# A change to a kernel

A Trainium2 kernel in raw Bass for eight cores. Each change is traced through the code before it is run; then its result is given, and at the end why.

## The inputs

From the reference program:

~~~python
kernel_name = 'mk_sandwich_d1_jaxref_1024_47e4a7'
def setup_inputs(seed: int = 0):
    np.random.seed(seed)
    _w = jnp.asarray
    def _L0_attn_setup():
        import jax, jax.numpy as jnp
        import numpy as np
        DIM = 1024
        HEADS = 16
        DIM_HEAD = 64
        B, S = (4, 2048)
        key = jax.random.key(seed)
        ks = jax.random.split(key, 6)
        sd = 1.0 / np.sqrt(DIM)
        return {'latents': jax.random.normal(ks[0], (B, S, DIM), dtype=jnp.float32), 'ln_gamma': jnp.ones((DIM,), dtype=jnp.float32), 'ln_beta': jnp.zeros((DIM,), dtype=jnp.float32), 'Wq': jax.random.normal(ks[1], (DIM, HEADS * DIM_HEAD), dtype=jnp.float32) * sd, 'Wk': jax.random.normal(ks[2], (DIM, HEADS * DIM_HEAD), dtype=jnp.float32) * sd, 'Wv': jax.random.normal(ks[3], (DIM, HEADS * DIM_HEAD), dtype=jnp.float32) * sd, 'Wo': jax.random.normal(ks[4], (HEADS * DIM_HEAD, DIM), dtype=jnp.float32) * sd}
    _L0_attn_in = _L0_attn_setup()
    def _L0_ffn_setup():
        import jax, jax.numpy as jnp
        import numpy as np
        DIM = 1024
        def _reference_tuple_inner(x, W_r, W_k, W_v, mu_r, mu_k):
            B, T, C = x.shape
            x_prev = jnp.concatenate([jnp.zeros((B, 1, C), x.dtype), x[:, :-1, :]], axis=1)
            xr = mu_r * x + (1.0 - mu_r) * x_prev
            xk = mu_k * x + (1.0 - mu_k) * x_prev
            r = jax.nn.sigmoid(jnp.einsum('btc,dc->btd', xr, W_r))
            k = jnp.einsum('btc,dc->btd', xk, W_k)
            k_act = jnp.square(jax.nn.relu(k))
            out = r * jnp.einsum('btc,dc->btd', k_act, W_v)
            new_state = x[:, -1, :]
            return (out, new_state)
        key = jax.random.key(seed)
        ks = jax.random.split(key, 6)
        B, T, C = (8, 2048, DIM)
        x = jax.random.normal(ks[0], (B, T, C), dtype=jnp.float32)
        s = 1.0 / np.sqrt(C)
        W_r = jax.random.uniform(ks[1], (C, C), jnp.float32, -s, s)
        W_k = jax.random.uniform(ks[2], (C, C), jnp.float32, -s, s)
        W_v = jax.random.uniform(ks[3], (C, C), jnp.float32, -s, s)
        mu_r = jax.random.uniform(ks[4], (C,), jnp.float32)
        mu_k = jax.random.uniform(ks[5], (C,), jnp.float32)
        return {'x': x, 'W_r': W_r, 'W_k': W_k, 'W_v': W_v, 'mu_r': mu_r, 'mu_k': mu_k}
    _L0_ffn_in = _L0_ffn_setup()
    _d = {
        "L0_attn_latents": _L0_attn_in["latents"],
        "L0_attn_ln_gamma": _L0_attn_in["ln_gamma"],
        "L0_attn_ln_beta": _L0_attn_in["ln_beta"],
        "L0_attn_Wq": _L0_attn_in["Wq"],
        "L0_attn_Wk": _L0_attn_in["Wk"],
        "L0_attn_Wv": _L0_attn_in["Wv"],
        "L0_attn_Wo": _L0_attn_in["Wo"],
        "L0_ffn_W_r": _L0_ffn_in["W_r"],
        "L0_ffn_W_k": _L0_ffn_in["W_k"],
        "L0_ffn_W_v": _L0_ffn_in["W_v"],
        "L0_ffn_mu_r": _L0_ffn_in["mu_r"],
        "L0_ffn_mu_k": _L0_ffn_in["mu_k"],
    }
    _x0 = _d["L0_attn_latents"]
    _d["L0_attn_latents"] = jax.random.normal(jax.random.fold_in(jax.random.key(seed), 1), (8, 4096, 1024), dtype=_x0.dtype)
    del _x0
    return _d
~~~

## The kernel

This version passes the check below. Parts that the changes do not touch are left out, as marked.

~~~python
import itertools
import numpy as np
from contextlib import ExitStack
import concourse.bass as bass
import concourse.mybir as mybir
from concourse.bass_utils import run_bass_kernel_spmd
F32 = mybir.dt.float32
BF16 = mybir.dt.bfloat16
AF = mybir.ActivationFunctionType
ALU = mybir.AluOpType
AX = mybir.AxisListType
EPS = 1e-5
def build_nc(S=4096, D=1024, H=16, dh=64):
    CT = D // 128
    NT = S // 128
    QC = S // 512
    KT = S // 128
    NP = H // 2
    EC = D // 512
    NPAIR = QC * NP
# ... lines 21 to 24 left out
    x_h = nc.dram_tensor("x", [S, D], F32, kind="ExternalInput").ap()
# ... lines 26 to 35 left out
    wb_h = {n: nc.dram_tensor(n + "_b", [D, D], BF16, kind="Internal").ap()
            for n in ("wo", "wrt", "wkt", "wvt")}
    x1_h = nc.dram_tensor("x1_h", [S, D], F32, kind="Internal").ap()
    with ExitStack() as top:
        E = top.enter_context
        def sem(name):
            return E(nc.semaphore(name))
        def sems(name, n):
            return [E(nc.semaphore(name + str(i))) for i in range(n)]
        d_const = sem("d_const")
        d_x = sems("d_x", 4)
        d_win = {n: sem("d_" + n) for n in ("wk", "wq", "wv")}
        d_wb = sem("d_wb")
        d_kqs = sems("d_kqs", NP)
# ... lines 50 to 55 stand in the diff
        d_out = sems("d_out", 2)
        s_ident = sem("s_ident")
        s_stat = sem("s_stat")
# ... lines 59 to 77 left out
        s_exp = sem("s_exp")
        s_av1 = sem("s_av1")
        s_av = sem("s_av")
        s_oev = sem("s_oev")
        s_bct = sem("s_bct")
        s_rec = sem("s_rec")
# ... lines 84 to 89 stand in the diff
        s_x1 = sem("s_x1")
        s_var2 = sem("s_var2")
        s_rs2 = sem("s_rs2")
        s_xn = sem("s_xn")
        s_mix = sem("s_mix")
        s_kact = sem("s_kact")
        s_var3 = sem("s_var3")
# ... lines 97 to 99 left out
        P = E(ExitStack()).enter_context
        ident_sb = P(nc.sbuf_tensor("ident_sb", [128, 128], BF16))
# ... lines 102 to 108 left out
        st_sb = [P(nc.sbuf_tensor(f"st{i}", [128, 12], F32)) for i in range(2)]
        mv_sb = [P(nc.sbuf_tensor(f"mv{i}", [128, 2], F32)) for i in range(2)]
        rs_sb = [P(nc.sbuf_tensor(f"rs{i}", [128, 1], F32)) for i in range(2)]
        mv1_sb = [P(nc.sbuf_tensor(f"mv1_{i}", [128, 2], F32)) for i in range(2)]
        rs1_sb = [P(nc.sbuf_tensor(f"rs1_{i}", [128, 1], F32)) for i in range(2)]
        mv2_sb = [P(nc.sbuf_tensor(f"mv2_{i}", [128, 2], F32)) for i in range(2)]
# ... lines 115 to 123 stand in the diff
        rec_sb = P(nc.sbuf_tensor("rec_sb", [32, 32], F32))
        bc_sb = P(nc.sbuf_tensor("bc_sb", [64, 1024], F32))
        at_sb = P(nc.sbuf_tensor("at_sb", [128, 2 * NP * 512], BF16))
        start = ExitStack()
        A = start.enter_context
# ... lines 129 to 132 left out
        betr_sb = A(nc.sbuf_tensor("betr_sb", [128, CT * 128], BF16))
        bqk_sb = A(nc.sbuf_tensor("bqk_sb", [128, 2 * NP], F32))
        bvb_sb = A(nc.sbuf_tensor("bvb_sb", [128, D], F32))
        w_sb = {n: A(nc.sbuf_tensor(n + "_sb", [128, CT * D], BF16)) for n in ("wk", "wq", "wv")}
        x_sb = A(nc.sbuf_tensor("x_sb", [128, 4 * D], F32))
        xa_sb = A(nc.sbuf_tensor("xa_sb", [128, 4 * D], BF16))
        xT_sb = A(nc.sbuf_tensor("xT_sb", [128, 2 * CT * 512], BF16))
# ... lines 140 to 147 left out
        ps_pj = A(nc.psum_tensor("ps_pj", [128, 2048], F32))
        ps_t = [A(nc.psum_tensor(f"ps_t{i}", [128, 1024], BF16)) for i in range(2)]
        ps_f = A(nc.psum_tensor("ps_f", [128, 512], F32))
        ps_n = A(nc.psum_tensor("ps_n", [128, 512], F32))
        start.close()
        wr_sb = P(nc.sbuf_tensor("wr_sb", [128, 2 * CT * D], BF16))
        xnT_sb = P(nc.sbuf_tensor("xnT_sb", [128, CT * 514], BF16))
        xrT_sb = P(nc.sbuf_tensor("xrT_sb", [128, CT * 512], BF16))
        xkT_sb = P(nc.sbuf_tensor("xkT_sb", [128, CT * 512], BF16))
        dm_sb = P(nc.sbuf_tensor("dm_sb", [128, 2 * 512], BF16))
        kact_sb = P(nc.sbuf_tensor("kact_sb", [128, CT * 512], BF16))
        k1_sb = P(nc.sbuf_tensor("k1_sb", [128, 2 * 512], BF16))
        rt_sb = P(nc.sbuf_tensor("rt_sb", [128, 4 * D], BF16))
        orow_sb = P(nc.sbuf_tensor("orow_sb", [128, 2 * D], F32))
        grow_sb = P(nc.sbuf_tensor("grow_sb", [128, 2 * D], F32))
# ... lines 163 to 168 stand in the diff
        alias.close()
        ps_bg = P(nc.psum_tensor("ps_bg", [128, 1024], F32))
        ps_o = P(nc.psum_tensor("ps_o", [128, 1024], F32))
        def landed(n, ring, size=16):
            return size * (n // ring + 1)
        def exp_n(idx, kt):
            return idx * KT + kt + 1
        UNITS = 3 * NP
        NUNIT = QC * UNITS
        TAIL = ([("o", j) for j in range(4)] + [("v", 0), ("v", 1)] + [("t", j) for j in range(4)]
                + [("v", 2), ("v", 3)] + [("r", j) for j in range(4)] + [("k", j) for j in range(4)])
        FIRST = dict(zip(TAIL, (12, 26, 40, 54, 68, 82, 97, 100, 103, 106, 108, 122, 136, 150, 164, 178,
                                192, 206, 220, 234)))
        WIDTH = 11
# ... lines 183 to 194 stand in the diff
            for (kind, j), first in FIRST.items():
                if kind == "t" and k == first:
                    found += [(kind, j, c) for c in range(CT)]
                elif kind != "t" and first <= k < first + WIDTH:
# ... lines 199 to 208 left out
        halves_at = {n: [] for n in range(KT + 3)}
        for j in range(KT):
            halves_at[first_half(j)].append((j, False))
# ... lines 212 to 217 stand in the diff
            for i in range(NT):
                if i >= 4:
                    e.wait_ge(s_xa, i - 3)
                e.dma_start(out=x_sb[:, i % 4 * D:(i % 4 + 1) * D],
                            in_=x_h[i * 128:(i + 1) * 128, :]).then_inc(d_x[i % 4], 16)
            def kv_load(idx):
                qc, pj, sl = idx // NP, idx % NP, idx % 2
                if idx >= 2:
                    e.wait_ge(s_av, idx - 1)
                e.dma_start(out=q_sb[:, sl * 512:(sl + 1) * 512],
                            in_=qt_h[pj * 128:(pj + 1) * 128, qc * 512:(qc + 1) * 512]).then_inc(d_kv[sl], 16)
                e.dma_start(out=kT_sb[:, sl * S:(sl + 1) * S],
                            in_=kt_h[pj * 128:(pj + 1) * 128, :]).then_inc(d_kv[sl], 16)
                e.dma_start(out=v_sb[:, sl * KT * VW:(sl + 1) * KT * VW], in_=v_h[pj]).then_inc(d_kv[sl], 16)
            def w_load(name, slot):
# ... lines 233 to 245 stand in the diff
                            in_=x1_h[t * 128:(t + 1) * 128, :]).then_inc(d_x1c[t % 2], 16)
            for o in range(NP):
                e.wait_ge(d_kqs[o], 16 * 2 * QC)
            for s in range(2):
                e.wait_ge(d_vs[s], 16 * (QC // 2))
            kv_load(0)
            for idx in range(NPAIR):
                qc, pj = idx // NP, idx % NP
                ch = qc - 1
# ... lines 255 to 270 left out
                if pj == 3 and ch >= 1:
                    x1c_load(4 * (ch - 1) + 2)
                    x1c_load(4 * (ch - 1) + 3)
                if pj == 5 and ch >= 0:
                    if ch >= 1:
                        bg_done(e, "v", ch - 1, 3)
                    w_load("wkt", 1)
                if pj == 7:
                    if ch >= 0:
                        bg_done(e, "r", ch, 3)
                    else:
# ... lines 282 to 307 stand in the diff
            e.memset(identf_sb[:], 1.0).then_inc(s_ident, 1)
            e.wait_ge(s_ident, 1)
            e.affine_select(ident_sb[:], identf_sb[:], [[-1, 128]], ALU.is_equal, 0.0, base=0,
# ... lines 311 to 317 left out
            def rstd(t, mv, rs, scale, eps, ready, done):
# ... lines 319 to 321 left out
                e.tensor_tensor(rs[t % 2][:], rs[t % 2][:], mhalf_sb[:], ALU.pow).then_inc(done, 1)
# ... lines 323 to 329 left out
            for n in range(QC):
                for u in range(UNITS):
# ... lines 332 to 343 left out
                    e.tensor_tensor(sq_sb[:, o * 512:(o + 1) * 512], kq_sb[:, o * 512:(o + 1) * 512],
                                    kq_sb[:, o * 512:(o + 1) * 512], ALU.mult).then_inc(s_sq, 1)
            e.wait_ge(s_prod, 1)
            e.tensor_tensor(root_sb[:], prod_sb[:], phalf_sb[:], ALU.pow).then_inc(s_root, 1)
# ... lines 348 to 358 stand in the diff
                rstd(t, mv2_sb, rs2_sb, 1.0, EPS, s_var2, s_rs2)
            def rstd3(t):
                rstd(t, mv3_sb, rs3_sb, 1.0, 4 * EPS, s_var3, s_rs3)
            for qc in range(1, QC):
                ch = qc - 1
                for k in range(NK):
                    if due("o", k, 1) is not None:
                        rstd1(4 * ch + due("o", k, 1))
                    if due("o", k, 5) is not None:
                        rstd2(4 * ch + due("o", k, 5))
                        x1_store(4 * ch + due("o", k, 5))
# ... lines 370 to 386 stand in the diff
            e.memset(mhalf_sb[:], -0.5)
            e.memset(phalf_sb[:], 0.5)
            e.memset(ps_n[:], 0.0)
            e.memset(stage_sb[64:96, :], 1.0)
# ... lines 391 to 405 stand in the diff
                    e.wait_ge(s_tr, t - 3)
                o = t % 4 * D
                e.tensor_scalar(xa_sb[:, o:o + D], x_sb[:, o:o + D], mv_sb[t % 2][:, 0:1], rs_sb[t % 2][:],
                                ALU.subtract, ALU.mult).then_inc(s_xa, 1)
            def take_tile(t):
                e.wait_ge(s_tr, t + 1)
                xo = t // 4 % 2 * CT * 512
                e.tensor_copy(xT_sb[:, xo:xo + CT * 512].rearrange("p (c s) -> p c s", s=512)
# ... lines 414 to 432 left out
            for n in range(QC):
                for u in range(UNITS):
                    unit, o = n * UNITS + u, u % NP
                    bank = ps_pj[:, unit % 4 * 512:(unit % 4 + 1) * 512]
# ... lines 437 to 441 left out
                    if n == 0 and u == 2 * NP:
                        for ec in range(EC):
                            e.wait_ge(s_fold_mm, 3 + ec)
                            e.tensor_copy(bvb_sb[:, ec * 512:(ec + 1) * 512], ps_f[:]).then_inc(s_fold, 1)
# ... lines 446 to 455 left out
                    else:
                        it, ec = o // EC, o % EC
                        if o == 0 and n >= 2:
                            e.wait_ge(d_vs[n % 2], landed(n - 2, 2))
                        vo = n % 2 * NP * 4 * VW
                        e.tensor_tensor(
# ... lines 462 to 465 left out
                            ALU.add).then_inc(s_pjv, 1)
# ... lines 467 to 486 left out
            for half in range(2):
                e.tensor_scalar(spread_sb[:, half * 4:(half + 1) * 4], ident_sb[:, 0:128:32],
                                root_sb[:, half:half + 1], -0.125, ALU.mult, ALU.mult).then_inc(s_spread, 1)
            e.wait_ge(s_bias_mm, 1)
            e.tensor_copy(bias_sb[:], ps_f[:, 0:NP]).then_inc(s_bias, 1)
            def pair_out(idx):
                if idx >= 1:
                    e.wait_ge(s_at, idx)
                e.wait_ge(s_av, idx + 1)
                e.tensor_copy(stage_sb[0:65, :], ps_o[0:65, :]).then_inc(s_oev, 1)
# ... lines 497 to 506 left out
            def pair_back(half):
                e.transpose(bc_sb[half * 32:(half + 1) * 32, :], turn_sb[:])
            def pair_norm(idx, r2):
                ao = (idx // NP % 2 * NP + idx % NP) * 512
                if r2 == 0:
                    e.drain()
                mult = e.tensor_tensor(at_sb[r2 * 64:(r2 + 1) * 64, ao:ao + 512], stage_sb[0:64, r2 * 512:(r2 + 1) * 512],
# ... lines 514 to 541 stand in the diff
                cols = xnT_sb[:].rearrange("p (c s) -> p c s", s=514)
                if ch == 0:
                    e.memset(cols[:, :, 1:2], 0.0)
                else:
                    e.tensor_copy(cols[:, :, 1:2], cols[:, :, 513:514])
                e.drain()
            def mix(c):
# ... lines 549 to 551 left out
                e.tensor_sub(dm, xnT_sb[:, a:a + 512], xnT_sb[:, b:b + 512])
                e.drain()
                e.scalar_tensor_tensor(xrT_sb[:, c * 512:(c + 1) * 512], dm, mur_sb[:, c:c + 1],
                                       xnT_sb[:, b:b + 512], ALU.mult, ALU.add)
# ... lines 556 to 568 stand in the diff
                e.tensor_copy(orow_sb[:, t % 2 * D:(t % 2 + 1) * D], ps_bg[:]).then_inc(s_bgfree, 1)
            def take_t(t):
                bg_done(e, "t", t // 4, t % 4)
                g = t % 4
                e.tensor_copy(xnT_sb[:].rearrange("p (c s) -> p c s", s=514)[:, :, 2 + g * 128:2 + (g + 1) * 128],
                              ps_tb[:].rearrange("p (c s) -> p c s", s=128)).then_inc(s_bgfree, 1)
            def take_k(ch, j):
                bg_done(e, "k", ch, j)
                if ch or j:
                    e.wait_ge(s_kact, 4 * ch + j)
                e.tensor_scalar_max(k1_sb[:], ps_bg[:], 0.0).then_inc(s_bgfree, 1)
            def square_k(j):
                e.drain()
                e.tensor_mul(kact_sb[:, j * 1024:(j + 1) * 1024], k1_sb[:], k1_sb[:]).then_inc(s_kact, 1)
            def take_v(t):
# ... lines 584 to 591 stand in the diff
                    take_o(t0 + due("o", k, 1))
                if ch >= 1 and due("v", k, 1) is not None:
                    take_v(t1 + due("v", k, 1))
                if due("k", k, 1) is not None:
                    take_k(ch, due("k", k, 1))
                if k == FIRST["t", 0]:
                    seam(ch)
                if due("t", k, 1) is not None:
                    take_t(t0 + due("t", k, 1))
# ... lines 601 to 632 left out
            pair_out(NPAIR - 1)
            pair_turn()
            pair_wide()
            pair_back(0)
# ... lines 637 to 669 stand in the diff
                    unit, o = n * UNITS + u, u % NP
                    if u < 2 * NP:
                        e.wait_ge(s_pjv, unit + 1)
# ... lines 673 to 680 left out
            def tanh(t):
                ch, j = t // 4, t % 4
                bg_done(e, "r", ch, j)
                if j == 0 and ch >= 1:
                    bg_done(e, "v", ch - 1, 3)
                    e.wait_ge(s_var3, 4 * ch)
                e.activation(rt_sb[:, j * D:(j + 1) * D], ps_bg[:], AF.Tanh, scale=0.5).then_inc(s_bgfree, 1)
            for qc in range(QC):
                for k in range(NK):
                    kt, idx = k % KT, qc * NP + k // KT
                    e.wait_ge(s_sct, exp_n(idx, kt))
                    if idx == 0 and kt == 0:
                        e.wait_ge(s_bias, 1)
                    bp, eo = kt % 2 * 1024, (idx * KT + kt) % RING * 1024
                    e.activation(exp_sb[:, eo:eo + 1024], ps_sc[:, bp:bp + 1024], AF.Exp,
# ... lines 696 to 703 stand in the diff
                if t >= 2:
                    e.wait_ge(s_trv, t - 1)
                for c in range(CT):
                    xo = t % 4 * D + c * 128
                    mm = e.transpose(ps_t[t % 2][:, c * 128:(c + 1) * 128], xa_sb[:, xo:xo + 128], ident_sb[:])
                mm.then_inc(s_tr, 1)
# ... lines 710 to 722 left out
            for n in range(QC):
                xo = n % 2 * CT * 512
                for u in range(UNITS):
                    unit, o = n * UNITS + u, u % NP
                    name = ("wk", "wq", "wv")[u // NP]
                    if n == 0 and u in (0, NP):
                        e.wait_ge(d_win[name], 16 * CT)
                        for j in range(NP):
                            for c in range(CT):
                                mm = e.matmul(ps_f[:, u + j:u + j + 1],
                                              w_sb[name][:, c * D + j * 128:c * D + (j + 1) * 128],
                                              betb_sb[:, c:c + 1], start=(c == 0), stop=(c == CT - 1))
                        mm.then_inc(s_fold_mm, 1)
                        e.wait_ge(s_fold, (u // NP + 1) * CT)
                    if n == 0 and u == 2 * NP:
                        e.wait_ge(d_win[name], 16 * CT)
                        for ec in range(EC):
                            if ec:
                                e.wait_ge(s_fold, 2 * CT + ec)
                            for c in range(CT):
                                mm = e.matmul(ps_f[:], betr_sb[:, c * 128:(c + 1) * 128],
                                              w_sb[name][:, c * D + ec * 512:c * D + (ec + 1) * 512],
                                              start=(c == 0), stop=(c == CT - 1))
                            mm.then_inc(s_fold_mm, 1)
                        e.wait_ge(s_fold, 3 * CT + EC)
# ... lines 748 to 755 left out
                    bank = ps_pj[:, unit % 4 * 512:(unit % 4 + 1) * 512]
                    for c in range(CT):
                        if u < 2 * NP:
                            mm = e.matmul(bank, w_sb[name][:, c * D + o * 128:c * D + (o + 1) * 128],
                                          xT_sb[:, xo + c * 512:xo + (c + 1) * 512],
                                          start=(c == 0), stop=(c == CT - 1))
                        else:
                            it, ec = o // EC, o % EC
                            mm = e.matmul(bank, xT_sb[:, xo + c * 512 + it * 128:xo + c * 512 + (it + 1) * 128],
                                          w_sb[name][:, c * D + ec * 512:c * D + (ec + 1) * 512],
                                          start=(c == 0), stop=(c == CT - 1))
                    mm.then_inc(s_pj, 1)
            e.wait_ge(s_spread, 2)
            e.matmul(ps_f[:, 0:NP], onesf_sb[:], spread_sb[:], start=True, stop=True).then_inc(s_bias_mm, 1)
            def av_half(idx, kt, second):
                n = idx * KT + kt
                if not second:
                    e.wait_ge(s_exp, exp_n(idx, kt))
                    if kt == 0 and idx >= 1:
                        e.wait_ge(s_oev, idx)
# ... lines 776 to 778 left out
                for half in range(2):
# ... lines 780 to 783 left out
                    mm = e.matmul(ps_o[0:65, r2 * 512:(r2 + 1) * 512], v_sb[lo:lo + 64, vo:vo + 65],
                                  exp_sb[lo:lo + 64, eo:eo + 512], start=(kt == 0 and not second),
                                  stop=(kt == KT - 1 and second))
                if not second:
                    mm.then_inc(s_av1, 1)
                elif kt == KT - 1:
                    mm.then_inc(s_av, 1)
            def row_wait(kind, ch, j):
                n = number[kind, ch, j]
                if n >= 1:
                    e.wait_ge(s_bgfree, n)
                if kind == "o" and j == 0:
                    e.wait_ge(s_at, NP * (ch + 1))
                    e.wait_ge(d_w[0], 16 * (2 * ch + 1))
                if kind == "r" and j == 0:
                    e.wait_ge(s_mix, CT * (ch + 1))
                    e.wait_ge(d_w[0], 16 * (2 * ch + 2))
                if kind == "k" and j == 0:
                    e.wait_ge(d_w[1], 16 * (2 * ch + 1))
                if kind == "v" and j == 0:
                    e.wait_ge(s_kact, 4 * (ch + 1))
                    if ch < QC - 1:
                        e.wait_ge(d_w[1], 16 * (2 * ch + 2))
                    else:
                        e.wait_ge(d_w[0], 16 * (2 * ch + 3))
                if kind == "t":
                    e.wait_ge(s_xn, 4 * ch + j + 1)
            def row_slot(kind, ch, j, i):
                if i == 0:
                    row_wait(kind, ch, j)
                if kind == "t":
                    mm = e.transpose(ps_tb[:, i * 128:(i + 1) * 128], xn_sb[:, j * D + i * 128:j * D + (i + 1) * 128],
                                     ident_sb[:])
                    if i == CT - 1:
                        mm.then_inc(s_bgmm, 1)
                    return
                if i == CT:
                    e.wait_ge(s_bghalf, halves[kind, ch, j] + 1)
                c = i % CT
                slot = 1 if kind == "k" or (kind == "v" and ch < QC - 1) else 0
                wo = (slot * CT + c) * D
                for half in range(2):
                    lo, bank = half * 64, half if i < CT else 1 - half
                    if kind == "o":
                        ao = (ch % 2 * NP + c) * 512 + j * 128
                        rows = at_sb[lo:lo + 64, ao:ao + 128]
                    elif kind == "r":
                        rows = xrT_sb[lo:lo + 64, c * 512 + j * 128:c * 512 + (j + 1) * 128]
                    else:
                        rows = kact_sb[lo:lo + 64, c * 512 + j * 128:c * 512 + (j + 1) * 128]
                    out = ps_bg[:, bank * 512:(bank + 1) * 512]
                    if kind == "k":
                        w = wr_sb[lo:lo + 64, wo + (2 * j + bank) * 128:wo + (2 * j + bank + 1) * 128]
                        mm = e.matmul(out, w, xkT_sb[lo:lo + 64, c * 512:(c + 1) * 512],
                                      start=(i == 0), stop=(i == 2 * CT - 1))
                    else:
                        mm = e.matmul(out, rows, wr_sb[lo:lo + 64, wo + bank * 512:wo + (bank + 1) * 512],
                                      start=(i == 0), stop=(i == 2 * CT - 1))
                if i == CT - 1:
                    mm.then_inc(s_bghalf, 1)
                if i == 2 * CT - 1:
                    mm.then_inc(s_bgmm, 1)
            e.wait_ge(s_bias, 1)
            for qc in range(QC):
                for k in range(NK):
# ... lines 849 to 851 left out
                    if n >= 2:
                        e.wait_ge(s_exp, n - 1)
                    if kt == 0:
                        e.wait_ge(d_kv[sl], landed(idx, 2, 48))
                    bp = kt % 2 * 1024
                    for r2 in range(2):
                        lo = r2 * 64
                        mm = e.matmul(ps_sc[:, bp + r2 * 512:bp + (r2 + 1) * 512],
                                      kT_sb[lo:lo + 64, sl * S + kt * 128:sl * S + (kt + 1) * 128],
                                      q_sb[lo:lo + 64, sl * 512:(sl + 1) * 512], start=True, stop=True)
                    mm.then_inc(s_sct, 1)
                    slots = slots_at(k) if qc >= 1 else []
                    slots = [(kind, chunk_of(qc, kind), j, i) for kind, j, i in slots if chunk_of(qc, kind) >= 0]
                    ready = [(idx - 1, j, second) for j, second in halves_at.get(kt + KT, []) if idx >= 1]
                    ready += [(idx, j, second) for j, second in halves_at[kt]]
                    for half in ready[:2]:
                        av_half(*half)
                    for slot in slots:
                        row_slot(*slot)
                    for half in ready[2:]:
                        av_half(*half)
# ... lines 873 to 884 stand in the diff
        block.scalar(scalar_prog)
        block.tensor(tensor_prog)
    return nc
def _prep_inputs(L0_attn_latents, L0_attn_ln_gamma, L0_attn_ln_beta, L0_attn_Wq,
                 L0_attn_Wk, L0_attn_Wv, L0_attn_Wo, L0_ffn_W_r, L0_ffn_W_k,
                 L0_ffn_W_v, L0_ffn_mu_r, L0_ffn_mu_k):
    D = np.asarray(L0_attn_Wq).shape[0]
    CT = D // 128
# ... lines 893 to 904 left out
def kernel(**inputs):
    x, com = _prep_inputs(**inputs)
    B, S, D = x.shape
# ... lines 908 to 911 left out
~~~

## The check

Each version is built for the chip and then run in the instruction-level simulator with its race detector on. The run must end, and the outputs must be finite and agree with the reference within bounds. A version can fail by a data race, a semaphore race, a deadlock, NaN or inf, wrong values, a read of memory that it has not written, or a refusal by the build. The simulator fills memory that was never written with NaN and refuses most reads of bytes that still belong to an earlier tile.

## Change 1, to the kernel above

~~~diff
--- before.py
+++ after.py
@@ -50,6 +50,9 @@
         d_vs = sems("d_vs", 2)
         d_kv = sems("d_kv", 2)
         d_w = sems("d_w", 2)
+        d_w3 = sem("d_w3")
+        d_xre = sem("d_xre")
+        d_x1e = sem("d_x1e")
         d_xr = sems("d_xr", 3)
         d_x1s = sems("d_x1s", 3)
         d_x1c = sems("d_x1c", 2)
@@ -84,6 +87,12 @@
         s_at = sem("s_at")
         s_bgmm = sem("s_bgmm")
         s_bghalf = sem("s_bghalf")
+        s_end = sem("s_end")
+        s_endfree = sems("s_endfree", 4)
+        s_orow = sem("s_orow")
+        s_seam = sem("s_seam")
+        s_xnT = sem("s_xnT")
+        s_relu = sem("s_relu")
         s_bgfree = sem("s_bgfree")
         s_var1 = sem("s_var1")
         s_rs1 = sem("s_rs1")
@@ -115,9 +124,19 @@
         rs2_sb = [P(nc.sbuf_tensor(f"rs2_{i}", [128, 1], F32)) for i in range(2)]
         mv3_sb = [P(nc.sbuf_tensor(f"mv3_{i}", [128, 2], F32)) for i in range(2)]
         rs3_sb = [P(nc.sbuf_tensor(f"rs3_{i}", [128, 1], F32)) for i in range(2)]
+        alias = ExitStack()
+        e4_sb = alias.enter_context(nc.sbuf_tensor("e4_sb", [128, 4 * D], F32))
+        alias.close()
         kT_sb = P(nc.sbuf_tensor("kT_sb", [128, 2 * S], BF16))
+        alias = ExitStack()
+        w3_sb = alias.enter_context(nc.sbuf_tensor("w3_sb", [128, CT * D], BF16))
+        alias.close()
         v_sb = P(nc.sbuf_tensor("v_sb", [128, 2 * KT * VW], BF16))
         q_sb = P(nc.sbuf_tensor("q_sb", [128, 2 * 512], BF16))
+        alias = ExitStack()
+        gx_sb = alias.enter_context(nc.sbuf_tensor("gx_sb", [128, 2 * D], F32))
+        x1e_sb = alias.enter_context(nc.sbuf_tensor("x1e_sb", [128, D], F32))
+        alias.close()
         exp_sb = P(nc.sbuf_tensor("exp_sb", [128, RING * 1024], BF16))
         stage_sb = P(nc.sbuf_tensor("stage_sb", [128, 1024], F32))
         turn_sb = P(nc.sbuf_tensor("turn_sb", [32, 1024], F32))
@@ -163,6 +182,9 @@
         x1_sb = P(nc.sbuf_tensor("x1_sb", [128, 3 * D], F32))
         x1c_sb = P(nc.sbuf_tensor("x1c_sb", [128, 2 * D], F32))
         xn_sb = P(nc.sbuf_tensor("xn_sb", [128, 4 * D], BF16))
+        alias = ExitStack()
+        ps_te = alias.enter_context(nc.psum_tensor("ps_te", [128, 8192], BF16))
+        alias.close()
         ps_sc = P(nc.psum_tensor("ps_sc", [128, 2048], F32))
         alias = ExitStack()
         ps_tb = alias.enter_context(nc.psum_tensor("ps_tb", [128, 1024], BF16))
@@ -183,12 +205,10 @@
         def chunk_of(qc, kind):
             return qc - 2 if kind == "v" else qc - 1
         number = {}
-        for qc in range(1, QC + 1):
+        for qc in range(1, QC):
             for kind, j in TAIL:
                 if chunk_of(qc, kind) >= 0:
                     number[kind, chunk_of(qc, kind), j] = len(number)
-        for j in range(4):
-            number["v", QC - 1, j] = len(number)
         halves = {b: i for i, b in enumerate(b for b in number if b[0] != "t")}
         def slots_at(k):
             found = []
@@ -212,6 +232,30 @@
             halves_at[first_half(j + 1) if j + 1 < KT else KT + 2].append((j, True))
         for n in halves_at:
             halves_at[n].sort()
+        C = QC - 1
+        END = ([("o", C, j) for j in range(4)] + [("v", C - 1, j) for j in range(4)] + [("t", C, j) for j in range(4)]
+               + [("r", C, j) for j in range(4)] + [("k", C, j) for j in range(4)] + [("v", C, j) for j in range(4)])
+        ended = {b: i for i, b in enumerate(END)}
+        def end_banks(n):
+            return (ps_bg[:], ps_sc[:, 0:1024], ps_sc[:, 1024:2048], ps_o[:])[n % 4]
+        def end_turned(n):
+            bank = (4, 0, 2, 6)[n % 4]
+            return ps_te[:, bank * 1024:(bank + 1) * 1024]
+        def x1_at(t):
+            return x1e_sb[:] if t == NT - 1 else x1_sb[:, t % 3 * D:(t % 3 + 1) * D]
+        def x1_came(e, t):
+            if t == NT - 1:
+                e.wait_ge(d_xre, 16)
+            else:
+                e.wait_ge(d_xr[t % 3], landed(t, 3))
+        def gated_at(t):
+            if t >= 4 * C:
+                return e4_sb[:, t % 4 * D:(t % 4 + 1) * D]
+            if t >= 4 * C - 2:
+                return gx_sb[:, t % 2 * D:(t % 2 + 1) * D]
+            return grow_sb[:, t % 2 * D:(t % 2 + 1) * D]
+        def end_done(e, kind, ch, j):
+            e.wait_ge(s_end, ended[kind, ch, j] + 1)
         def bg_done(e, kind, ch, j):
             e.wait_ge(s_bgmm, number[kind, ch, j] + 1)
         def sync_prog(e):
@@ -233,13 +277,18 @@
                 e.dma_start(out=wr_sb[:, slot * CT * D:(slot + 1) * CT * D].rearrange("p (c d) -> p c d", d=D),
                             in_=wb_h[name].rearrange("(c p) d -> p c d", p=128)).then_inc(d_w[slot], 16)
             def x_load(t):
-                if t >= 3:
+                if t == NT - 1:
+                    e.wait_ge(s_av, NPAIR)
+                elif t >= 3:
                     e.wait_ge(d_x1s[t % 3], landed(t - 3, 3))
                     e.wait_ge(s_xn, t - 2)
-                e.dma_start(out=x1_sb[:, t % 3 * D:(t % 3 + 1) * D],
-                            in_=x_h[t * 128:(t + 1) * 128, :]).then_inc(d_xr[t % 3], 16)
+                e.dma_start(out=x1_at(t),
+                            in_=x_h[t * 128:(t + 1) * 128, :]).then_inc(d_xre if t == NT - 1 else d_xr[t % 3], 16)
             def x1c_load(t):
-                e.wait_ge(d_x1s[t % 3], landed(t, 3))
+                if t == NT - 1:
+                    e.wait_ge(d_x1e, 16)
+                else:
+                    e.wait_ge(d_x1s[t % 3], landed(t, 3))
                 if t >= 2:
                     e.wait_ge(s_out, t - 1)
                 e.dma_start(out=x1c_sb[:, t % 2 * D:(t % 2 + 1) * D],
@@ -282,26 +331,22 @@
                         e.wait_ge(s_bias, 1)
                         e.wait_ge(d_wb, 4 * CT * 16)
                     w_load("wo", 0)
-            ch = QC - 1
-            bg_done(e, "k", ch - 1, 3)
+            for it in range(3):
+                x_load(4 * C + it)
+            bg_done(e, "k", C - 1, 3)
             w_load("wvt", 1)
-            for it in range(3):
-                x_load(4 * ch + it)
-            x1c_load(4 * (ch - 1))
-            x1c_load(4 * (ch - 1) + 1)
-            x_load(4 * ch + 3)
-            bg_done(e, "o", ch, 3)
+            e.wait_ge(s_av, NPAIR)
+            e.dma_start(out=w3_sb[:].rearrange("p (c d) -> p c d", d=D),
+                        in_=wb_h["wkt"].rearrange("(c p) d -> p c d", p=128)).then_inc(d_w3, 16)
+            x_load(4 * C + 3)
+            x1c_load(4 * (C - 1))
+            x1c_load(4 * (C - 1) + 1)
+            end_done(e, "o", C, 3)
             w_load("wrt", 0)
-            x1c_load(4 * (ch - 1) + 2)
-            x1c_load(4 * (ch - 1) + 3)
-            bg_done(e, "v", ch - 1, 3)
-            w_load("wkt", 1)
-            x1c_load(4 * ch)
-            x1c_load(4 * ch + 1)
-            bg_done(e, "r", ch, 3)
-            w_load("wvt", 0)
-            x1c_load(4 * ch + 2)
-            x1c_load(4 * ch + 3)
+            x1c_load(4 * (C - 1) + 2)
+            x1c_load(4 * (C - 1) + 3)
+            for it in range(4):
+                x1c_load(4 * C + it)
             for s in range(2):
                 e.wait_ge(d_out[s], 16 * (NT // 2))
         def gpsimd_prog(e):
@@ -348,11 +393,11 @@
             def x1_store(t):
                 e.wait_ge(s_x1, t + 1)
                 e.dma_start(out=x1_h[t * 128:(t + 1) * 128, :],
-                            in_=x1_sb[:, t % 3 * D:(t % 3 + 1) * D]).then_inc(d_x1s[t % 3], 16)
+                            in_=x1_at(t)).then_inc(d_x1e if t == NT - 1 else d_x1s[t % 3], 16)
             def out_store(t):
                 e.wait_ge(s_out, t + 1)
                 e.dma_start(out=out_h[t * 128:(t + 1) * 128, :],
-                            in_=grow_sb[:, t % 2 * D:(t % 2 + 1) * D]).then_inc(d_out[t % 2], 16)
+                            in_=gated_at(t)).then_inc(d_out[t % 2], 16)
             def rstd1(t):
                 rstd(t, mv1_sb, rs1_sb, 1.0, EPS, s_var1, s_rs1)
             def rstd2(t):
@@ -370,17 +415,32 @@
                     if ch >= 1 and due("v", k, 2) is not None:
                         rstd3(4 * (ch - 1) + due("v", k, 2))
                         out_store(4 * (ch - 1) + due("v", k, 2))
-            ch = QC - 1
-            for j in range(4):
-                rstd1(4 * ch + j)
-                rstd2(4 * ch + j)
-                x1_store(4 * ch + j)
-            for j in range(4):
-                rstd3(4 * (ch - 1) + j)
-                out_store(4 * (ch - 1) + j)
-            for j in range(4):
-                rstd3(4 * ch + j)
-                out_store(4 * ch + j)
+            a, b = 4 * (C - 1), 4 * C
+            rstd1(b)
+            rstd1(b + 1)
+            rstd2(b)
+            x1_store(b)
+            rstd1(b + 2)
+            rstd2(b + 1)
+            x1_store(b + 1)
+            rstd1(b + 3)
+            rstd2(b + 2)
+            x1_store(b + 2)
+            rstd2(b + 3)
+            x1_store(b + 3)
+            for t in (a, a + 2):
+                rstd3(t)
+                rstd3(t + 1)
+                out_store(t)
+                out_store(t + 1)
+            rstd3(b)
+            rstd3(b + 1)
+            out_store(b)
+            rstd3(b + 2)
+            out_store(b + 1)
+            rstd3(b + 3)
+            out_store(b + 2)
+            out_store(b + 3)
         def vector_prog(e):
             e.memset(onesb_sb[:], 1.0)
             e.memset(onesf_sb[:], 1.0)
@@ -391,15 +451,15 @@
             e.memset(vst_sb[:], 1.0).then_inc(s_vones, 1)
             e.drain()
             turn = itertools.count()
-            def stats(src, off, mv, done):
+            def stats(src, mv, done):
                 st = st_sb[next(turn) % 2]
                 for half in range(EC):
-                    e.bn_stats(st[:, half * 6:half * 6 + 6], src[:, off + half * 512:off + (half + 1) * 512])
+                    e.bn_stats(st[:, half * 6:half * 6 + 6], src[:, half * 512:(half + 1) * 512])
                 e.drain()
                 e.bn_aggr(mv[:], st[:, 0:6 * EC]).then_inc(done, 1)
             def x_stats(t):
                 e.wait_ge(d_x[t % 4], landed(t, 4))
-                stats(x_sb, t % 4 * D, mv_sb[t % 2], s_stat)
+                stats(x_sb[:, t % 4 * D:(t % 4 + 1) * D], mv_sb[t % 2], s_stat)
             def x_apply(t):
                 e.wait_ge(s_rstd, t + 1)
                 if t >= 4:
@@ -514,28 +574,29 @@
                                        bc_sb[:, r2 * 512:(r2 + 1) * 512], ALU.mult)
                 if r2 == 1:
                     mult.then_inc(s_at, 1)
+            def orow_at(t):
+                if t >= 4 * C:
+                    return e4_sb[:, t % 4 * D:(t % 4 + 1) * D]
+                return orow_sb[:, t % 2 * D:(t % 2 + 1) * D]
             def residual1(t):
-                oo, xo = t % 2 * D, t % 3 * D
                 e.wait_ge(s_rs1, t + 1)
-                e.tensor_scalar(orow_sb[:, oo:oo + D], orow_sb[:, oo:oo + D], mv1_sb[t % 2][:, 0:1],
+                e.tensor_scalar(orow_at(t), orow_at(t), mv1_sb[t % 2][:, 0:1],
                                 rs1_sb[t % 2][:], ALU.subtract, ALU.mult)
                 e.drain()
-                e.wait_ge(d_xr[t % 3], landed(t, 3))
-                e.tensor_tensor(x1_sb[:, xo:xo + D], x1_sb[:, xo:xo + D], orow_sb[:, oo:oo + D],
-                                ALU.add).then_inc(s_x1, 1)
+                x1_came(e, t)
+                e.tensor_tensor(x1_at(t), x1_at(t), orow_at(t), ALU.add).then_inc(s_x1, 1)
             def stats1(t):
                 e.drain()
-                stats(orow_sb, t % 2 * D, mv1_sb[t % 2], s_var1)
+                stats(orow_at(t), mv1_sb[t % 2], s_var1)
             def stats2(t):
                 e.drain()
-                stats(x1_sb, t % 3 * D, mv2_sb[t % 2], s_var2)
+                stats(x1_at(t), mv2_sb[t % 2], s_var2)
             def stats3(t):
                 e.drain()
-                stats(grow_sb, t % 2 * D, mv3_sb[t % 2], s_var3)
+                stats(gated_at(t), mv3_sb[t % 2], s_var3)
             def norm2(t):
-                xo = t % 3 * D
                 e.wait_ge(s_rs2, t + 1)
-                e.tensor_scalar(xn_sb[:, t % 4 * D:(t % 4 + 1) * D], x1_sb[:, xo:xo + D], mv2_sb[t % 2][:, 0:1],
+                e.tensor_scalar(xn_sb[:, t % 4 * D:(t % 4 + 1) * D], x1_at(t), mv2_sb[t % 2][:, 0:1],
                                 rs2_sb[t % 2][:], ALU.subtract, ALU.mult).then_inc(s_xn, 1)
             def seam(ch):
                 e.drain()
@@ -556,13 +617,12 @@
                 e.scalar_tensor_tensor(xkT_sb[:, c * 512:(c + 1) * 512], dm, muk_sb[:, c:c + 1],
                                        xnT_sb[:, b:b + 512], ALU.mult, ALU.add).then_inc(s_mix, 1)
             def final(t):
-                go = t % 2 * D
                 e.wait_ge(s_rs3, t + 1)
-                e.tensor_scalar(grow_sb[:, go:go + D], grow_sb[:, go:go + D], mv3_sb[t % 2][:, 0:1],
+                e.tensor_scalar(gated_at(t), gated_at(t), mv3_sb[t % 2][:, 0:1],
                                 rs3_sb[t % 2][:], ALU.subtract, ALU.mult)
                 e.drain()
                 e.wait_ge(d_x1c[t % 2], landed(t, 2))
-                e.tensor_tensor(grow_sb[:, go:go + D], grow_sb[:, go:go + D], x1c_sb[:, go:go + D],
+                e.tensor_tensor(gated_at(t), gated_at(t), x1c_sb[:, t % 2 * D:(t % 2 + 1) * D],
                                 ALU.add).then_inc(s_out, 1)
             def take_o(t):
                 bg_done(e, "o", t // 4, t % 4)
@@ -584,8 +644,15 @@
                 bg_done(e, "v", t // 4, t % 4)
                 if t >= 2:
                     e.wait_ge(d_out[t % 2], landed(t - 2, 2))
-                e.scalar_tensor_tensor(grow_sb[:, t % 2 * D:(t % 2 + 1) * D], rt_sb[:, t % 4 * D:(t % 4 + 1) * D],
+                e.scalar_tensor_tensor(gated_at(t), rt_sb[:, t % 4 * D:(t % 4 + 1) * D],
                                        1.0, ps_bg[:], ALU.add, ALU.mult).then_inc(s_bgfree, 1)
+            def take_end_v(t):
+                n = ended["v", t // 4, t % 4]
+                end_done(e, "v", t // 4, t % 4)
+                if t < 4 * C - 2:
+                    e.wait_ge(d_out[t % 2], landed(t - 2, 2))
+                e.scalar_tensor_tensor(gated_at(t), rt_sb[:, t % 4 * D:(t % 4 + 1) * D], 1.0, end_banks(n),
+                                       ALU.add, ALU.mult).then_inc(s_endfree[n % 4], 1)
             def row_step(ch, k):
                 t0, t1 = 4 * ch, 4 * (ch - 1)
                 if due("o", k, 1) is not None:
@@ -637,33 +704,62 @@
             pair_back(1)
             pair_norm(NPAIR - 1, 0)
             pair_norm(NPAIR - 1, 1)
-            ch = QC - 1
-            for t in range(4 * ch, 4 * ch + 4):
-                take_o(t)
+            a, b = 4 * (C - 1), 4 * C
+            seam(C)
+            e.engine_nop().then_inc(s_seam, 1)
+            def stats1_end(t):
+                e.wait_ge(s_orow, t % 4 + 1)
                 stats1(t)
-                residual1(t)
-                stats2(t)
-                norm2(t)
-            for t in range(4 * (ch - 1), 4 * (ch - 1) + 2):
-                take_v(t)
-                stats3(t)
-                final(t)
-            seam(ch)
-            for t in range(4 * ch, 4 * ch + 4):
-                take_t(t)
+            stats1_end(b)
+            stats1_end(b + 1)
+            residual1(b)
+            residual1(b + 1)
+            stats2(b)
+            stats1_end(b + 2)
+            stats2(b + 1)
+            norm2(b)
+            stats1_end(b + 3)
+            residual1(b + 2)
+            norm2(b + 1)
+            residual1(b + 3)
+            stats2(b + 2)
+            take_end_v(a)
+            stats2(b + 3)
+            norm2(b + 2)
+            take_end_v(a + 1)
+            norm2(b + 3)
+            take_end_v(a + 2)
+            take_end_v(a + 3)
+            e.wait_ge(s_xnT, 4)
             for c in range(CT):
                 mix(c)
-            for t in range(4 * (ch - 1) + 2, 4 * ch):
-                take_v(t)
-                stats3(t)
-                final(t)
-            for j in range(4):
-                take_k(ch, j)
-                square_k(j)
-            for t in range(4 * ch, 4 * ch + 4):
-                take_v(t)
-                stats3(t)
-                final(t)
+            def square_end(j):
+                e.wait_ge(s_relu, j + 1)
+                e.tensor_mul(kact_sb[:, j * 1024:(j + 1) * 1024], k1_sb[:], k1_sb[:]).then_inc(s_kact, 1)
+            stats3(a)
+            stats3(a + 1)
+            final(a)
+            final(a + 1)
+            square_end(0)
+            stats3(a + 2)
+            square_end(1)
+            stats3(a + 3)
+            final(a + 2)
+            square_end(2)
+            final(a + 3)
+            square_end(3)
+            take_end_v(b)
+            stats3(b)
+            take_end_v(b + 1)
+            stats3(b + 1)
+            final(b)
+            take_end_v(b + 2)
+            stats3(b + 2)
+            final(b + 1)
+            take_end_v(b + 3)
+            stats3(b + 3)
+            final(b + 2)
+            final(b + 3)
         def scalar_prog(e):
             for n in range(QC):
                 for u in range(UNITS):
@@ -696,8 +792,27 @@
                                  bias=bias_sb[:, k // KT:k // KT + 1], scale=0.125).then_inc(s_exp, 1)
                     if qc >= 1 and due("r", k, 0) is not None:
                         tanh(4 * (qc - 1) + due("r", k, 0))
-            for t in range(4 * (QC - 1), 4 * QC):
-                tanh(t)
+            for j in range(4):
+                n = ended["o", C, j]
+                end_done(e, "o", C, j)
+                e.activation(e4_sb[:, j * D:(j + 1) * D], end_banks(n), AF.Copy).then_inc(s_orow, 1)
+            e.wait_ge(s_seam, 1)
+            for j in range(4):
+                n = ended["t", C, j]
+                end_done(e, "t", C, j)
+                e.activation(xnT_sb[:].rearrange("p (c s) -> p c s", s=514)[:, :, 2 + j * 128:2 + (j + 1) * 128],
+                             end_turned(n).rearrange("p (c s) -> p c s", s=128), AF.Copy).then_inc(s_xnT, 1)
+            e.wait_ge(s_endfree[3], 1)
+            for j in range(4):
+                n = ended["r", C, j]
+                end_done(e, "r", C, j)
+                e.activation(rt_sb[:, j * D:(j + 1) * D], end_banks(n), AF.Tanh,
+                             scale=0.5).then_inc(s_endfree[n % 4], 1)
+            for j in range(4):
+                n = ended["k", C, j]
+                end_done(e, "k", C, j)
+                e.wait_ge(s_kact, 4 * C + j)
+                e.activation(k1_sb[:], end_banks(n), AF.Relu).then_inc(s_relu, 1)
         def tensor_prog(e):
             def give_tile(t):
                 e.wait_ge(s_xa, t + 1)
@@ -873,12 +988,82 @@
             for n in (KT, KT + 1, KT + 2):
                 for j, second in halves_at[n]:
                     av_half(NPAIR - 1, j, second)
-            for kind, j in TAIL:
-                for i in range(CT if kind == "t" else 2 * CT):
-                    row_slot(kind, chunk_of(QC, kind), j, i)
+            def end_wait(n):
+                kind = END[n][0]
+                if n == 0:
+                    e.wait_ge(s_bgfree, len(number))
+                elif n < 3:
+                    e.wait_ge(s_exp, NPAIR * KT - 2 + n)
+                elif n == 3:
+                    e.wait_ge(s_oev, NPAIR)
+                elif END[n - 4][0] == "o":
+                    e.wait_ge(s_orow, n - 3)
+                elif END[n - 4][0] == "t":
+                    e.wait_ge(s_xnT, n % 4 + 1)
+                elif END[n - 4][0] == "k":
+                    e.wait_ge(s_relu, n % 4 + 1)
+                else:
+                    e.wait_ge(s_endfree[n % 4], {"v": 1, "r": 2}[END[n - 4][0]])
+            def end_mm(kind, ch, j, c):
+                n = ended[kind, ch, j]
+                banks = end_banks(n)
+                for ec in range(EC):
+                    if kind == "o":
+                        ao = (ch % 2 * NP + c) * 512 + j * 128
+                        left, right = at_sb[:, ao:ao + 128], wr_sb[:, c * D + ec * 512:c * D + (ec + 1) * 512]
+                    elif kind == "r":
+                        left = xrT_sb[:, c * 512 + j * 128:c * 512 + (j + 1) * 128]
+                        right = wr_sb[:, c * D + ec * 512:c * D + (ec + 1) * 512]
+                    elif kind == "k":
+                        left = w3_sb[:, c * D + (2 * j + ec) * 128:c * D + (2 * j + ec + 1) * 128]
+                        right = xkT_sb[:, c * 512:(c + 1) * 512]
+                    else:
+                        left = kact_sb[:, c * 512 + j * 128:c * 512 + (j + 1) * 128]
+                        right = wr_sb[:, (CT + c) * D + ec * 512:(CT + c) * D + (ec + 1) * 512]
+                    mm = e.matmul(banks[:, ec * 512:(ec + 1) * 512], left, right, start=(c == 0), stop=(c == CT - 1))
+                if c == CT - 1:
+                    mm.then_inc(s_end, 1)
+            e.wait_ge(s_at, NPAIR - 1)
+            e.wait_ge(d_w[0], 16 * (2 * C + 1))
             for j in range(4):
-                for i in range(2 * CT):
-                    row_slot("v", QC - 1, j, i)
+                end_wait(j)
+                for c in range(CT - 1):
+                    end_mm("o", C, j, c)
+            e.wait_ge(s_at, NPAIR)
+            for j in range(4):
+                end_mm("o", C, j, CT - 1)
+            e.wait_ge(s_kact, 4 * C)
+            e.wait_ge(d_w[1], 16 * (2 * (C - 1) + 2))
+            for j in range(4):
+                end_wait(4 + j)
+                for c in range(CT):
+                    end_mm("v", C - 1, j, c)
+            for j in range(4):
+                n = 8 + j
+                end_wait(n)
+                e.wait_ge(s_xn, 4 * C + j + 1)
+                for c in range(CT):
+                    mm = e.transpose(end_turned(n)[:, c * 128:(c + 1) * 128],
+                                     xn_sb[:, j * D + c * 128:j * D + (c + 1) * 128], ident_sb[:])
+                mm.then_inc(s_end, 1)
+            e.wait_ge(d_w[0], 16 * (2 * C + 2))
+            for j in range(4):
+                end_wait(12 + j)
+            for c in range(CT):
+                e.wait_ge(s_mix, CT * C + c + 1)
+                for j in range(4):
+                    end_mm("r", C, j, c)
+            e.wait_ge(d_w3, 16)
+            for j in range(4):
+                end_wait(16 + j)
+                for c in range(CT):
+                    end_mm("k", C, j, c)
+            for c in range(CT):
+                e.wait_ge(s_kact, 4 * C + c // 2 + 1)
+                for j in range(4):
+                    if c == 0:
+                        end_wait(20 + j)
+                    end_mm("v", C, j, c)
         block.sync(sync_prog)
         block.gpsimd(gpsimd_prog)
         block.vector(vector_prog)
~~~

### Trace

1. Hunks in order.
- Semaphores d_w3, d_xre, d_x1e, s_end, s_endfree[4], s_orow, s_seam, s_xnT, s_relu are added.
- SBUF aliases: e4_sb (16 KiB per partition) over kT_sb, w3_sb (16 KiB) over the start of v_sb, gx_sb (8 KiB) and x1e_sb (4 KiB) over exp_sb.
- PSUM alias ps_te (16 KiB, all eight banks).
- `number` loses chunk C=7's pieces and "v" of chunk 6; END numbers 24 pieces, on four rotating bank pairs.
- Sync tail: new load order, w3 load, x_load(31) into x1e_sb.
- GpSimd tail: new rstd and store order. Vector: address helpers, new tail.
- Scalar: copies for o and t, tanh for r, Relu for k. Tensor: whole-K matmuls with end_wait.

2. Do the aliases land on dead bytes? kT_sb is 2*4096*2 = 16384 bytes and e4_sb is 4*1024*4 = 16384: exact. w3_sb is 8*1024*2 = 16384, allocated where v_sb starts; v_sb has 2*32*VW*2 = 128*VW bytes, and matmuls read `vo:vo+65`, so VW may be 65 or 130. At 65, v_sb is 8320 bytes. At 130 (two halves at 64 rows each per r2, pair of heads) it is 16640. kv_load moves `v_h[pj]` of KT*VW columns for two heads, each 65 wide, so VW is at least 130, and 16384 fits. gx_sb opens after q_sb: 8192 then x1e_sb 4096, total 12288, over exp_sb of RING*2048 bytes. RING is not printed; with six or more slots it fits inside exp_sb, otherwise it reaches stage_sb.

3. Who last uses those bytes? e4 is first written by Scalar after s_end 1, whose matmuls follow all QK matmuls on the tensor queue; MATMULs complete in program order, so kT is read out. w3 is loaded after `e.wait_ge(s_av, NPAIR)`: the last AV matmul has read v_sb. x1e is loaded after the same wait in x_load(31): exp reads are finished. gx is written by take_end_v(a+2), t=30-? With C=7, a=24, b=28: gated_at(26), t >= 26, gives gx. That follows s_end 7, after all AV. kT loads into these regions ended earlier, as d_kv was waited on by Tensor. If exp_sb were short, stage_sb's last use, pair_norm(1), precedes on Vector; x1e, by DMA after s_av, is the exposed case. AV lag: halves reach KT+2 and the ring must hold that many exps, which cannot be fixed from the print.

4. PSUM layout. ps_sc is banks 0-3, if alias ps_te starts there. Then ps_bg and ps_o follow; ps_tb is an alias before alias.close() around ps_bg, so ps_bg is 4-5, ps_o 6-7. end_banks: n%4=0 is ps_bg (4,5), 1 is banks 0,1, 2 is 2,3, 3 is 6,7. end_turned uses banks 4,0,2,6 of 1024 bf16 = 2 KiB: exact and matching. 8192*2 = 16 KiB is legal. Transpose output is bf16 from bf16 input, legal, as ps_tb does.

5. end_wait. n=0: s_bgfree >= len(number), all earlier background pieces taken. Do all of them add s_bgfree? Remaining pieces are o,t,r,k for chunks 0..6-1... qc runs 1..7, so chunk_of is 0..6 for o/t/r/k and 0..5 for v. C=7 is QC-1; in-loop Vector takes ch=qc-1=0..6, and v up to chunk 5. So END's o,7 and v,6 match, and the in-loop consumers match. n=1: s_exp >= 256*... NPAIR=64, KT=32: 2048-1=2047, whose exp used kt=30, bp=0, banks 0,1. n=2: 2048, kt=31, banks 2,3. n=3: s_oev 64, the last pair_out reading ps_o. All right.
 n=4..7 (v,6): predecessors "o": s_orow n-3 =1..4, the copy of o j. Right. n=8..11 (t): predecessors v: s_endfree[n%4]>=1. n=12..15 (r): predecessors t: s_xnT n%4+1. n=16..19 (k): predecessors r: s_endfree >= 2. n=20..23: s_relu. All match.

6. s_endfree[3] has increments by Vector (take_end_v(a+3), first) and Scalar (tanh). Could they meet a wait out of order? Scalar waits `s_endfree[3] >= 1` before any tanh, and Vector's four takes go in order, so the first increments 0..3 precede. Third increments (take_end_v(b+j)) are waited by nobody; they follow s_end for v,7, after end_wait(16+j) met 2. Closed. That same wait protects rt_sb: tanh overwrites rows that take_end_v(a..a+3) reads, and the fourth take follows the others on Vector. In-order completion on one engine: queue is FIFO, and s_endfree[3] of the last write implies earlier reads done.

7. Tensor deadlock probe. v,6: s_kact >= 28 = 4*(6+1), met by square_k in loop for chunk 6; d_w[1] >= 16*14. Slot 1 loads: pj5 with ch>=0 loads wkt (7), wvt per chunk. wvt for chunk 6 is the tail load, so the 14th. Chunk's k waits 2*ch+1=13, v 14. Right. d_w[0]: o 7 needs 15th: pj7 loads wo for each qc 0..7 (8) plus wrt for 7 chunks = 15. wrt tail is 16th, needed as 2*7+2 = 16. It loads after end_done o,3, so wo is free. wvt remains in slot 1 for v,7: right side uses (CT+c). The deleted wkt load no longer overwrites it.

8. Tail load order on Sync: x_load(28..30) come before `bg_done k,6,3`. x_load(28) waits d_x1s[1] landed(25) and s_xn 26, from chunk 6 in the loop: fine. These came early because x1 slots 28%3=1, 29%3=2, 30%3=0. Slot-0 previous tile is 27: landed(27,3), s_xn 28. But x1c_load(24) after: it waits d_x1s only. It waits s_out 23; chunk-5 finals in loop at qc=7. d_xr: tile 31 would have been slot 1, now d_xre. x1c_load(31) waits d_x1e. Final of t=31 waits d_x1c landed(31,2). In x1c_load(28) s_out>=27, final(26). Vector reaches final(a+2) without needing x1c(28). x1c_load(26) waits s_out 25: final(24), before which x1c(24) landed. Closed. x1c_load(25) comes before end_done(o,3) on Sync: it needs s_out 24 = final(23), in loop. So wrt is not blocked.

9. Vector order. stats1_end(b), (b+1) need s_orow 1,2. stats use mv1_sb[t%2]: stats1(b+2) overwrites mv1[0], read by residual1(b), earlier on Vector, and by rstd1(b) on GpSimd, which residual1 waited for. stats1(b+3) after residual1(b+1). stats2(b+2) writes mv2[0] after norm2(b); stats2(b+3) after norm2(b+1). GpSimd rs1[0] for b+2 is written after s_var1 of b+2, after residual1(b) was issued earlier; the drain in stats1 orders it. Rs2: rstd2(b+2) after s_var2 of b+2, after norm2(b) issued. Good.
 GpSimd order: rstd1(b),rstd1(b+1),rstd2(b),x1_store(b),rstd1(b+2),rstd2(b+1),... Vector gives s_var1 29,30, x1 29,30, var2 29, var1 31, var2 30, norm2(b), var1 32, residual b+2 needs rs1 31, norm2(b+1) rs2 30, residual b+3 needs rs1 32. GpSimd rstd1(b+3) follows x1_store(b+1), available. No cycle. x1_store(b+2) waits s_x1 31.

10. Vector take_end_v(a) needs s_end 5, i.e. v,6,0, whose Tensor waits s_orow 1: fine. grow: d_out landed(22,2), from GpSimd's loop out_store: fine. t=26,27 go to gx, so no wait on stores of 24,25. In take_end_v(b), e4 is rewritten: read by residual1 earlier on Vector, done.
 mv3: stats3(a), stats3(a+1), final(a), final(a+1), then stats3(a+2): fine. stats3(b) after final(a+2). stats3(b+2) after final(b); stats3(b+3) after final(b+1). GpSimd's rstd3 order: a,a+1, store a, a+1, a+2,a+3, stores; needs var3(a+3) before out_store(a+2): program has it before. b: rstd3(b),(b+1), store(b), rstd3(b+2), store b+1... Vector stats3(b+2) before final(b+1), fine.
 final(a+2) waits x1c 26, from Sync after s_out 25. Fine.

11. d_out semaphores: out stores of 26 and 28 share d_out[0] in flight without a waiter until the end, where 16*16 is the total. Gpsimd issues them. Only the final sum is waited: no partial meaning. x1c ring: x1c_load(29) waits s_out 28. d_x1c[t%2] waits are spaced by finals. Fine.

12. seam(C) now comes before the takes: it copies column 513 into 1 and Scalar writes 2.. after s_seam. seam's copy must follow take_t(27), mix reads of chunk 6: Vector itself, in order with drains. Is the engine_nop after seam's closing `e.drain()` legal? It reaches the engine, as the Trainium skill says for ENGINE_NOP (VectorE, "Two Vector instructions with no wait between them"), so its increment is in-order after the drain. Scalar's writes versus mix(c) of chunk 6: before seam. Closed. Tensor's xn transposes precede norm2 overwrites: norm2(b) writes xn slot 0, formerly guarded by take_t in Vector order, in loop done.

13. mix waits s_xnT 4, which needs t pieces, which need s_endfree for v,6 and s_xn; Vector has done all before. mix overwrites xrT/xkT: xrT read by r,6 and xkT by k,6. take_k(6,3) in loop waited bg_done k, and r precedes it. Good. Tensor r: s_mix >= 57..64, CT increments of one per c. Good.

14. k: k1_sb written by Scalar after s_kact >= 28+j; Vector square_end(0) waits s_relu 1. Scalar j=0: s_kact 28 means square_k(3) of chunk 6 read k1. kact overwritten by square_end: Tensor v,6 read it all: v,6 j=3 done by take_end_v(a+3). Good. Scalar order: tanh before relu; r matmuls need only xnT, mix. s_relu waits on Tensor n=20+j. v,7 with c outer: at c=0, wait s_kact 29 then end_wait(20..23) needs relu all four: relu j needs s_kact 28+j, by Vector's square_end(j-1), between which Vector does stats3/final of chunk 6; no reliance on v,7. No cycle. `start=(c==0)` opens groups in distinct banks, two each; fine.

15. o: `s_at >= NPAIR-1` then c<7 for at_sb, with the last pair's column block c=7 after s_at 64. c index is the pair, 128 rows: right. n=3 waits s_oev 64 before the c=7 part, Vector pair_out gives it: no cycle. Scalar Copy and Relu are in every table set, and the activation form is legal; PSUM bf16 reads by Scalar are legal, outputs are SBUF. identical weights row split: full K=128 versus two 64 halves sums the same.

16. pair_norm reads stage_sb, not ps_o, and pair_back's bc_sb is SBUF. wb_h["wkt"] is read after d_wb waits by the same queue. Sync's x_load(31) passes only s_av, while Vector's stats2(31) waits d_xre through residual1. s_kact, s_bgfree counts otherwise unchanged; take_v's in-loop d_out waits stay.

17. Weighing. Every wait traced has its producer, each alias's prior reader is ordered, and banks match. The riskiest access is x1e_sb and gx_sb over exp_sb; `e.wait_ge(s_av, NPAIR)` closes it, subject to the unprinted RING. Some left-out lines, such as row_step's remaining calls, hold residual risk. The forecast is that the version passes.

Verdict before the run: it passes the check (chance of passing: 80 in 100).

### Result

The version passed the check. It also gave the right result on a Trainium2 chip.

## Why change 1 passed

A near version failed with a semaphore race:

~~~text
SemaphoreRace: DVE (I-5123) waits for semaphore $125 d_xr1 >= 160, which can be met by SP (I-576) (incremented it to 160) and also by SP (I-588) (incremented it to 176): on hardware the wait may pass after either.
~~~

From that version to this one:

~~~diff
--- before.py
+++ after.py
@@ -52,4 +52,6 @@
         d_w = sems("d_w", 2)
         d_w3 = sem("d_w3")
+        d_xre = sem("d_xre")
+        d_x1e = sem("d_x1e")
         d_xr = sems("d_xr", 3)
         d_x1s = sems("d_x1s", 3)
@@ -242,4 +244,9 @@
         def x1_at(t):
             return x1e_sb[:] if t == NT - 1 else x1_sb[:, t % 3 * D:(t % 3 + 1) * D]
+        def x1_came(e, t):
+            if t == NT - 1:
+                e.wait_ge(d_xre, 16)
+            else:
+                e.wait_ge(d_xr[t % 3], landed(t, 3))
         def gated_at(t):
             if t >= 4 * C:
@@ -277,7 +284,10 @@
                     e.wait_ge(s_xn, t - 2)
                 e.dma_start(out=x1_at(t),
-                            in_=x_h[t * 128:(t + 1) * 128, :]).then_inc(d_xr[t % 3], 16)
+                            in_=x_h[t * 128:(t + 1) * 128, :]).then_inc(d_xre if t == NT - 1 else d_xr[t % 3], 16)
             def x1c_load(t):
-                e.wait_ge(d_x1s[t % 3], landed(t, 3))
+                if t == NT - 1:
+                    e.wait_ge(d_x1e, 16)
+                else:
+                    e.wait_ge(d_x1s[t % 3], landed(t, 3))
                 if t >= 2:
                     e.wait_ge(s_out, t - 1)
@@ -384,5 +394,5 @@
                 e.wait_ge(s_x1, t + 1)
                 e.dma_start(out=x1_h[t * 128:(t + 1) * 128, :],
-                            in_=x1_at(t)).then_inc(d_x1s[t % 3], 16)
+                            in_=x1_at(t)).then_inc(d_x1e if t == NT - 1 else d_x1s[t % 3], 16)
             def out_store(t):
                 e.wait_ge(s_out, t + 1)
@@ -574,5 +584,5 @@
                                 rs1_sb[t % 2][:], ALU.subtract, ALU.mult)
                 e.drain()
-                e.wait_ge(d_xr[t % 3], landed(t, 3))
+                x1_came(e, t)
                 e.tensor_tensor(x1_at(t), x1_at(t), orow_at(t), ALU.add).then_inc(s_x1, 1)
             def stats1(t):
~~~

The fault lay in tile 31's load. `x1_at` gives it `x1e_sb`, so `x_load(31)` waits only `e.wait_ge(s_av, NPAIR)` and drops the wait for tile 28's store. That store waits `s_x1`, which follows Vector's residual of tile 28. For other tiles it kept a later load behind the earlier wait.

In the near version tiles 28 and 31 both counted on d_xr1: 28 % 3 = 31 % 3 = 1. `landed(28, 3)` is 16 × 10 = 160, and tile 31 makes it 176. The message has exactly these: DVE waits for 160, SP increments to 160 and to 176. Only tile 28 waits for 160 on d_xr1, its tenth load, and tile 31 is its eleventh, so I-5123 belongs to `residual1(28)`, I-576 to `x_load(28)` and I-588 to `x_load(31)`.

The rule is in the message and agrees with the Trainium skill (DMA: Bandwidth & Descriptors): two DMAs in flight on one semaphore can fill each other's counts, so where a wait is for less than their total and nothing places the earlier transfer's completion or that wait before the later DMA, the later buffer needs a semaphore of its own. Here `d_xre if t == NT - 1` and `x1_came` supply it.

`d_x1e` does the same for tile 31's store: `x1c_load(28)` also waits for 160, on d_x1s[1], which that store could raise to 176. No run shows that failure separately (not run).

The trace in hindsight. The forecast was right, but its closing reason was not the deciding one. Step 8 came nearest: "tile 31 would have been slot 1, now d_xre", and step 16 noted that `x_load(31)` "passes only s_av". The two were never joined into the shared count 160 against 176. Step 17 instead named the `exp_sb` alias as riskiest. Three remarks are wrong or loose without touching the verdict. Step 8's "it waits d_x1s only" is wrong, as its next sentence shows: `x1c_load(24)` also waits `s_out` 23. Step 14's "r matmuls need only xnT, mix" leaves out the wait on `d_w[0]` that step 7 counted. Step 3's "the ring must hold that many exps" is loose: KT+2 is the last step index, three past the last key tile, not a number of exps. Step 2 rested on unprinted VW and RING, and step 7's load counts partly on left-out lines. The pass settles the doubt over RING for this simulator run and this chip run.

To carry over. When a DMA is moved to its own buffer and loses its old wait, check whether its completion semaphore is still shared with an earlier transfer when nothing now places either that transfer's completion or its waiter's wait before it.
